# A change to a kernel

A Trainium2 kernel in Tile for eight cores. Each change is traced through the code before it is run; then its result is given, and at the end why.

## The inputs

From the reference program:

~~~python
kernel_name = 'mk_adaln_d1_jaxref_r8_2fb08e'
~~~

The reference program's inputs, by name, type and shape, before any split over the cores:

~~~text
L0_attn_x: bfloat16 [8, 1024, 128]
L0_attn_enc_q: bfloat16 [8, 128, 16]
L0_attn_enc_v: bfloat16 [8, 128, 16]
L0_attn_metric_w1: bfloat16 [128, 64]
L0_attn_metric_b1: bfloat16 [64]
L0_attn_metric_w2: bfloat16 [64, 128]
L0_attn_metric_b2: bfloat16 [128]
L0_attn_base_metric: bfloat16 [8, 16]
L0_attn_hebb_U: bfloat16 [8, 16, 4]
L0_attn_hebb_V: bfloat16 [8, 4, 16]
L0_attn_decoder: bfloat16 [128, 128]
L0_ffn_Wr: bfloat16 [8, 128]
L0_ffn_A: bfloat16 [8, 64, 128]
L0_ffn_Bw: bfloat16 [8, 128, 64]
L0_c: bfloat16 [8, 128]
L0_wmod: bfloat16 [128, 768]
~~~

## The kernel

This version passes the check below. Parts that the changes do not touch are left out, as marked.

~~~python
from contextlib import ExitStack
import numpy as np
import concourse.bass as bass
from concourse import mybir
D = mybir.dt
A = mybir.AluOpType
F = mybir.ActivationFunctionType
X = mybir.AxisListType.X
NH, HD, T, DM = 8, 16, 1024, 128
BIG = 60000.0
SC = 0.25
CHUNKS = ((0, 1, 2), (3,))
def input_shard_spec():
    s = ("core_a", "core_b", "hbm")
    return {"L0_attn_x": (s, None, None), "L0_c": (s, None)}
def _tables():
    p = np.arange(128)
    cols, parts = {}, []
    off = 0
    def add(name, arr):
        nonlocal off
        arr = np.asarray(arr, dtype=np.float64)
        cols[name] = (off, arr.shape[1])
        parts.append(arr)
        off += arr.shape[1]
# ... lines 26 to 29 left out
    add("mask", np.tile(np.concatenate([prev, np.zeros((128, 32)), cur], 1), (1, 4)))
# ... lines 31 to 56 left out
def _layers():
    for p in (1, 2, 4, 8, 16):
        k = p
        while k >= 1:
            yield p, k
            k //= 2
def kernel(tc, ins, outs):
    nc = tc.nc
    V, S, G, P = nc.vector, nc.scalar, nc.gpsimd, nc.tensor
    f16, f32, bf = D.float16, D.float32, D.bfloat16
    out = outs[0]
    big, cols, sm = _tables()
    NB = big.shape[1]
# ... lines 70 to 73 left out
    LNEXP = "natural_log_exp_and_others"
    with ExitStack() as es:
        sb = es.enter_context(tc.sbuf_pool(name="sb", bufs=1))
        pp = ExitStack()
        ps = pp.enter_context(tc.tile_pool(name="ps", bufs=8, space=bass.MemoryType.PSUM, reuse_waits="tile"))
        def bank(dt=f32, name="bk"):
            return ps.tile([128, 512 if dt == f32 else 1024], dt, name=name, tag="bk")
        def tl(shape, dt, name, **kw):
            return sb.tile(shape, dt, name=name, **kw)
# ... lines 83 to 128 left out
        def cst(name):
            o, n = cols[name]
            return cb[:, o:o + n]
        ident = ident_t[:]
        FT = tl([128, 8, 2, 4, 32], f16, "FT")
# ... lines 134 to 146 left out
        ET = mybir.EngineType
# ... lines 148 to 155 left out
        mcol = tl([128, 6], f32, "mcol")
        m1 = tl([128, 2], f32, "m1")
        ca1, cb1 = m1[:, 0:1], m1[:, 1:2]
        sa16 = tl([128, 1], f16, "sa16")
        wq1 = tl([128, 128], f16, "wq1")
        wqc = tl([128, 128], f16, "wqc")
        qrow = tl([128, 128], f16, "qrow")
        st = tl([128, 8, 6], f32, "st")
        mv = tl([128, 8, 2], f32, "mv")
        lv = tl([128, 8], f32, "lv")
        rstd = tl([128, 8], f32, "rstd")
        xT = tl([128, 8, 128], bf, "xT")
        xn = tl([128, 8, 128], f16, "xn")
        hT = tl([128, 64 + T], f16, "hT")
        qt = tl([128, 8, 128], f16, "qt")
        qtm = tl([128, 4, 128], f16, "qtm")
        xc = tl([128, 8, 128], f16, "xc")
        modp = bank(name="modp")
        def bs(k):
            V.bn_stats(st[:, k, :], x8[:, k, :])
        def ba(k):
            V.bn_aggr(mv[:, k, :], st[:, k, :])
        def mkxn(E_, k):
            E_.tensor_scalar(xn[:, k, :], x8[:, k, :], mv[:, k, 0:1], rstd[:, k:k + 1], A.subtract, A.mult)
        G.tensor_copy(wvec[:, 0:1], cs[:, 3:4])
        warm = bank(name="warm")
        sbk = {}
        with tc.manual_schedule(engines={ET.DVE, ET.PE, ET.Activation, ET.Pool}):
            S.activation(ec[:], ccol[:], F.Exp, scale=-1.0)
            def vpz(g):
                G.memset(vp[:, g:g + 8].rearrange("p b h e -> p (b h e)").bitcast(f32), 0.0)
# ... lines 187 to 194 left out
            def xtr(hf):
                xp_ = bank(name="xp_")
                for k in range(4 * hf, 4 * hf + 4):
                    P.matmul(xp_[:, 128 * (k % 4):128 * (k % 4) + 128], lhsT=x8[:, k, :], rhs=ident, start=True, stop=True)
                return xp_
            def xte(hf, xp_):
                S.activation(xT[:, 4 * hf:4 * hf + 4, :], xp_[:].rearrange("p (k n) -> p k n", k=4), F.Copy)
            def rsd(a, b):
                S.activation(lv[:, a:b], mv[:, a:b, 1], F.Ln, bias=cs[:, 1:2])
                S.activation(rstd[:, a:b], lv[:, a:b], F.Exp, scale=-0.5)
            xp0 = xtr(0)
            xte(0, xp0)
            V.tensor_tensor(scol[:], ec[:], ccol[:], A.mult)
            for j in range(2):
                P.matmul(modp[:, j:j + 1], lhsT=wmod[:, 128 * j:128 * j + 128], rhs=scol[:], start=True, stop=True)
            bs(2)
            bs(3)
            ba(2)
            ba(3)
            bs(4)
            V.tensor_scalar(m1[:, 0:1], modp[:, 1:2], 1.0, None, A.add)
            V.tensor_copy(sa16[:], modp[:, 0:1])
            V.tensor_copy(mcol[:, 0:2], modp[:, 0:2])
            bs(5)
            V.tensor_scalar(wq1[:], wqf, ca1, None, A.mult)
            ba(4)
            ba(5)
            rsd(0, 4)
            wqp = bank(name="wqp")
            P.matmul(wqp[:, 128:256], lhsT=sa16[:].to_broadcast([128, 128]), rhs=wqf, start=True, stop=True)
            P.matmul(wqp[:, 0:128], lhsT=cen[:], rhs=wq1[:], start=True, stop=True)
            S.activation(wqc[:], wqp[:, 0:128], F.Copy)
            S.activation(qrow[:], wqp[:, 128:256], F.Copy)
            xp1 = xtr(1)
            xte(1, xp1)
            bs(6)
            bs(7)
            ba(6)
            ba(7)
            rsd(4, 8)
            G.tensor_copy(b1f[:], b1[:])
            G.tensor_scalar(b2s[:], bmr[:].rearrange("o h e -> o (h e)"), 10.0, None, A.mult)
            G.tensor_tensor(b2s[:], b2s[:], b2r[:], A.add)
            G.tensor_copy(bb[:, 0, :], b2s[:])
            bbi = G.tensor_tensor(bb[:, 1, :], b2s[:], bb[:, 0, :], A.subtract)
            mkxn(G, 5)
            pts = []
            for j in range(2):
                pts.append(bank(name="pt"))
                for k in range(4):
                    P.matmul(pts[j][:, 128 * k:128 * k + 128], lhsT=xT[:, 4 * j + k, :], rhs=wqc[:], start=True, stop=True)
            for k in range(5):
                V.scalar_tensor_tensor(qt[:, k, :], pts[k // 4][:, 128 * (k % 4):128 * (k % 4) + 128], rstd[:, k:k + 1], qrow[:], A.mult, A.add)
            for k in range(5, 8):
                S.activation(qtm[:, k - 4, :], pts[1][:, 128 * (k - 4):128 * (k - 4) + 128], F.Copy, scale=rstd[:, k:k + 1])
            S.preload_act_table_set("gelu_and_others")
            V.tensor_scalar(qt[:, 0:5, :], qt[:, 0:5, :], 0.0, None, A.max)
            V.tensor_tensor(qt[:, 5:8, :], qtm[:, 1:4], qrow[:].unsqueeze(1).to_broadcast([128, 3, 128]), A.add)
            V.tensor_scalar(qt[:, 5:8, :], qt[:, 5:8, :], 0.0, None, A.max)
            zp = bank(name="zp")
            for k in range(8):
                P.matmul(zp[:, 0:1], lhsT=qt[:, k, :], rhs=wvec[:], start=(k == 0), stop=(k == 7))
            sig = tl([128, 1], f16, "sig")
            V.tensor_copy(sig[:], zp[:, 0:1])
            P.matmul(zp[0:64, 1:2], lhsT=w1[:], rhs=sig[:], start=True, stop=True)
            gel = tl([64, 1], f16, "gel")
            S.activation(gel[:], zp[0:64, 1:2], F.Gelu, bias=b1f[:])
            S.preload_act_table_set(LNEXP)
            mp = bank(name="mp")
            for j in range(2):
                P.matmul(mp[:, 0:128], lhsT=ones1[:], rhs=bb[:, j, :], start=(j == 0), stop=False)
            P.matmul(mp[:, 0:128], lhsT=gel[:].to_broadcast([64, 128]), rhs=w2[:], start=False, stop=True)
            for j in range(2, 6):
                P.matmul(modp[:, j:j + 1], lhsT=wmod[:, 128 * j:128 * j + 128], rhs=scol[:], start=True, stop=True)
            for k in range(5):
                mkxn(V, k)
            V.tensor_copy(mcol[:, 2:6], modp[:, 2:6])
            V.tensor_scalar(m1[:, 1:2], mcol[:, 4:5], 1.0, None, A.add)
            ua = tl([128, 128], f32, "ua")
            mps = tl([128, 128], f32, "mps")
            u0 = tl([128, 128], f32, "u0")
            V.tensor_copy(mps[:], mp[:, 0:128])
            V.scalar_tensor_tensor(ua[:], mps[:], -1.0, mps[:], A.mult, A.min)
            V.tensor_scalar(u0[:], mps[:], 0.1, 0.0, A.mult, A.max)
            S.activation(ua[:], ua[:], F.Exp, scale=0.1)
            S.activation(ua[:], ua[:], F.Ln, bias=1.0)
            V.tensor_tensor(ua[:], ua[:], u0[:], A.add)
            S.activation(ua[:], ua[:], F.Ln, scale=SC * SC)
            srow = tl([128, 128], f16, "srow")
            srow_ins = S.activation(srow[:], ua[:], F.Exp, scale=0.5)
            for k in (6, 7):
                mkxn(G, k)
            ub = tl([128, 8, 4], f16, "ub")
            G.tensor_tensor(ub[:], hu[:].unsqueeze(1).to_broadcast([128, 8, 4]), cst("m32").rearrange("p (h k) -> p h k", h=8), A.mult)
            g2 = mcol[:, 2:6:3]
            gsg = tl([128, 2], f32, "gsg")
            gab = tl([128, 2], f32, "gab")
            gcol = tl([128, 2], f16, "gcol")
            G.tensor_scalar(gsg[:], g2, -1.0, None, A.mult)
            G.tensor_scalar(gab[:, 1:2], g2[:, 1:2], gsg[:, 1:2], None, A.max)
            G.tensor_scalar(gab[:, 0:1], g2[:, 0:1], gsg[:, 0:1], None, A.max)
            G.tensor_scalar(gab[:], gab[:], 0.25, None, A.max)
            G.tensor_scalar(gsg[:], g2, 0.0, 2.0, A.is_ge, A.mult)
            G.tensor_scalar(gsg[:], gsg[:], -1.0, None, A.add)
            G.tensor_tensor(gcol[:], gsg[:], gab[:], A.mult)
            cps = tl([128, 130], f16, "cps")
            G.tensor_scalar(cps[:, 0:128], cst("cent"), cb1, None, A.mult)
            G.tensor_copy(cps[:, 128:129], mcol[:, 3:4])
            for g in range(8, 32, 8):
                vpz(g)
            for k in range(8):
                G.tensor_scalar(xc[:, k, :], x8[:, k, :], mv[:, k, 0:1], None, A.subtract)
            for hq in range(4):
                sbk[0, hq] = bank(name="sp_")
                P.matmul(sbk[0, hq][:, 0:384], lhsT=ident, rhs=cst("mask"), start=True, stop=False, skip_group_check=True)
            for _ in range(8):
                P.matmul(warm[:], lhsT=ident, rhs=qt[:, 0:4, :].rearrange("p k n -> p (k n)"), start=True, stop=True)
        qc = tl([128, T], f16, "qc")
        gt = tl([128, T], f16, "gt")
# ... lines 314 to 318 left out
        def fmul(a, n):
            bs = slice(a, a + n)
            fq = FT[:, bs].rearrange("p b t q e -> p b (t q) e")
            V.tensor_tensor(fq[:, :, :, 0:16], qt[:, bs, :].rearrange("p b (h e) -> p b h e", e=16), srow[:].rearrange("p (h e) -> p h e", e=16).unsqueeze(1).to_broadcast([128, n, 8, 16]), A.mult)
            S.activation(sq[:, bs], fq[:, :, :, 0:16], F.Square)
        def fred(a, n):
            bs = slice(a, a + n)
            V.tensor_reduce(nn[:, bs], sq[:, bs], X, A.add)
        def fhl(j):
            js = slice(4 * j, 4 * j + 4)
            fq = FT[:, js].rearrange("p b t q e -> p b (t q) e")
            nb_ = nn[:, js].unsqueeze(3).to_broadcast([128, 4, 8, 2])
            V.tensor_copy(fq[:, :, :, 16:20:2], nb_)
            V.tensor_tensor(fq[:, :, :, 17:20:2], nb_, fq[:, :, :, 16:20:2], A.subtract)
        def ftr(u):
            fps[u] = [bank(f16, name="fp") for _ in range(2 if u == 0 else 1)]
            for f_ in fps[u]:
                for b in range(2):
                    for t in range(2):
                        P.transpose(f_[:, 256 * t + 128 * b:256 * t + 128 * b + 128], FT[:, 2 * u + b, t].rearrange("p q e -> p (q e)"), ident)
        def fev(u, kind):
            fv = fps[u][-1 if kind else 0][:, 0:512].rearrange("p (t n) -> p t n", t=2)
            o = 256 * u
            dst = lt[:, :, o:o + 256] if kind else ft[:, :, 64 + o:320 + o]
            sc_, bi_ = cs[:, 4 + 2 * kind:5 + 2 * kind], cs[:, 5 + 2 * kind:6 + 2 * kind]
            if u == 3 or (u == 0 and kind):
                S.activation(dst, fv, F.Identity, bias=bi_, scale=sc_)
            else:
                V.tensor_scalar(dst, fv, sc_, bi_, A.mult, A.add)
        R = [16 * len(c) for c in CHUNKS]
        K = [tl([128, 96, R[c]], f16, f"K{c}") for c in range(2)]
        EE = [tl([128, 96, R[c]], f16, f"EE{c}") for c in range(2)]
        nbuf = [[tl([128, 64, R[c]], f16, f"n{c}{i}") for i in range(2)] for c in range(2)]
        def layer(c, li, rs, src, dst, defer=False):
            ops = []
            def tt(o, a, b, op):
                ops.append(lambda: V.tensor_tensor(o, a, b, op))
            def cp(o, a):
                ops.append(lambda: V.tensor_copy(o, a))
            emit_layer(c, li, rs, src, dst, tt, cp)
            if not defer:
                for f in ops:
                    f()
            return ops
        def emit_layer(c, li, rs, src, dst, tt, cp):
# ... lines 364 to 375 left out
            def fl(ap):
                if len(ap.shape) == 5:
                    return ap.rearrange("p b m k r -> p b m (k r)") if rs == slice(0, R[c]) else ap
                return ap.rearrange("p b k r -> p b (k r)") if rs == slice(0, R[c]) else ap
            for a_, b_, x_, y_ in prs:
                tt(fl(x_), fl(a_), fl(b_), A.min)
                tt(fl(y_), fl(a_), fl(b_), A.max)
            if k != p:
                assert rs == slice(0, R[c])
                n = 2 * p // k
                se = src[:, 0:64, :].rearrange("p (b n k) r -> p b n (k r)", n=n, k=k)
                de = dst[:, 0:64, :].rearrange("p (b n k) r -> p b n (k r)", n=n, k=k)
                cp(de[:, :, 0::n - 1], se[:, :, 0::n - 1])
        LAY = list(_layers())
        def kmin(c, rs):
            V.tensor_tensor(K[c][:, 0:32, rs], K[c][:, 0:32, rs], K[c][:, 64:96, rs], A.min)
        def scores(c, ul):
            u = CHUNKS[c][ul]
            bks = [sbk[u, hq] if (u, hq) in sbk else bank(name="sp_") for hq in range(4)]
            for hq in range(4):
                if (u, hq) in sbk:
                    continue
                P.matmul(bks[hq][:, 0:384], lhsT=ident, rhs=cst("mask"), start=True, stop=False, skip_group_check=True)
            for t in range(2):
                for bpl in range(2):
                    for s in range(4):
                        for hq in range(4):
                            pr = slice(32 * hq, 32 * hq + 32)
                            g = 8 * u + 4 * bpl + s
                            o = 96 * (2 * t + bpl)
                            P.matmul(bks[hq][32 * s:32 * s + 32, o:o + 96], lhsT=lt[pr, t, 32 * g:32 * g + 32], rhs=ft[pr, t, 32 * g:32 * g + 96], start=False, stop=True, skip_group_check=True)
            return bks
        def sevac(c, ul, bks, hqs, E_):
            rs = slice(16 * ul, 16 * ul + 16)
            kv = K[c][:, :, rs].rearrange("p c (b t q) -> p q t b c", t=2, q=4)
            for hq in hqs:
                src = bks[hq][:, 0:384].rearrange("p (t b c) -> p t b c", t=2, b=2)
                if E_ is S:
                    last = S.activation(kv[:, hq], src, F.Relu)
                else:
                    last = V.tensor_scalar(kv[:, hq], src, 0.0, None, A.max)
            return last
        def first(ul):
            rs = slice(16 * ul, 16 * ul + 16)
            kmin(0, rs)
            layer(0, 0, rs, K[0], nbuf[0][0])
        with tc.issue_after(srow_ins.ins), tc.manual_schedule(engines={ET.DVE, ET.PE, ET.Activation}):
# ... lines 423 to 437 left out
            fev(1, 1)
            ftr(2)
            sevac(0, 0, b0, range(4), S)
            b1_ = scores(0, 1)
            ftr(3)
            fev(2, 0)
            fev(2, 1)
            sevac(0, 1, b1_, range(4), S)
            first(0)
            b2_ = scores(0, 2)
            sevac(0, 2, b2_, range(4), S)
            first(1)
            fev(3, 0)
            fev(3, 1)
            layer(0, 1, slice(0, 32), nbuf[0][0], nbuf[0][1])
            first(2)
            layer(0, 1, slice(32, 48), nbuf[0][0], nbuf[0][1])
            b3_ = scores(1, 0)
            last = sevac(1, 0, b3_, range(4), S)
        def expop(c, ul):
            rs = slice(16 * ul, 16 * ul + 16)
            d = tl([128, 64, 16], f32, "dd", tag="dd", bufs=2)
            yield S.activation(d[:], K[c][:, 0:64, rs], F.Ln, bias=cs[:, 0:1], scale=1.0 / (SC * SC))
            yield S.activation(d[:], d[:], F.Exp, scale=0.5)
            S.activation(EE[c][:, 0:64, rs], d[:], F.Exp, scale=-1.0)
            G.tensor_tensor(EE[c][:, 64:96, rs], EE[c][:, 0:32, rs], cst("mc").unsqueeze(2).to_broadcast([128, 32, 16]), A.mult)
            yield G.tensor_tensor(EE[c][:, 0:32, rs], EE[c][:, 0:32, rs], EE[c][:, 64:96, rs], A.subtract)
        st_ = {}
        qsc = tl([128, 8, 8, 16], f16, "qsc")
        def pieces1():
            for hf in range(2):
                tp = bank(f16, name="tp")
                for k in range(4):
                    P.transpose(tp[:, 128 * k:128 * k + 128], xn[:, 4 * hf + k, :], ident)
                S.activation(hT[:, 64 + 512 * hf:64 + 512 * hf + 512], tp[:, 0:512], F.Identity, bias=mcol[:, 0:1], scale=ca1)
                if hf == 0:
                    G.tensor_copy(hT[:, 0:64], hT[:, 64:65].to_broadcast([128, 64]))
                yield
            for hf in range(2):
                tp = bank(f16, name="tp")
                for k in range(4):
                    P.transpose(tp[:, 128 * k:128 * k + 128], qt[:, 4 * hf + k, :], ident)
                S.activation(qc[:, 512 * hf:512 * hf + 512], tp[:, 0:512], F.Copy)
                yield
            for gq in range(8):
                pv = bank(name="pv")
                for b in range(4):
                    g = 4 * gq + b
                    P.matmul(pv[0:96, 128 * b:128 * b + 128], lhsT=hT[:, 32 * g:32 * g + 96], rhs=wvf, start=True, stop=True)
                vv = vp[0:96, 4 * gq:4 * gq + 4].rearrange("p b (a two) (x e) -> p (b a) (two x) e", two=2, x=2)[:, :, 0:4:3, :]
                S.activation(vv, pv[0:96, :].rearrange("p (ba two e) -> p ba two e", two=2, e=16), F.Relu)
                yield
            pb = bank(name="pb")
            fbv = fb[:].rearrange("h (j e) r -> h j (e r)", j=4)
            for j in range(4):
                P.matmul(pb[:, 128 * j:128 * j + 128], lhsT=fbv[:, j, :], rhs=ident, start=True, stop=True)
            S.activation(bt[:], pb[:].rearrange("p (j d) -> p j d", j=4), F.Copy)
            yield
            pa = bank(name="pa")
            for j in range(4):
                P.matmul(pa[:, 128 * j:128 * j + 128], lhsT=fa[:, j, :], rhs=ident, start=True, stop=True)
            S.activation(at[:], pa[:].rearrange("p (j d) -> p j d", j=4), F.Copy)
            yield
            for j in range(4):
                pj = bank(name="pj")
                P.matmul(pj[:, 0:129], lhsT=at[:, j, :], rhs=cps[:, 0:129], start=True, stop=True)
                S.activation(ap_[:, j, 0:129], pj[:, 0:129], F.Copy)
            yield
            for ul in (1, 2, 0):
                yield from expop(0, ul)
            qs = tl([128, T], f16, "qs")
            nqt = bank(name="nqt")
            for j in range(2):
                S.activation(qs[:, 512 * j:512 * j + 512], qc[:, 512 * j:512 * j + 512], F.Square, scale=1.0 / 16)
                for b in range(4 * j, 4 * j + 4):
                    P.matmul(nqt[:, 8 * b:8 * b + 8], lhsT=qs[:, 128 * b:128 * b + 128], rhs=cst("h8"), start=True, stop=True)
                yield
            nqs = tl([128, 64], f32, "nqs")
            S.activation(nqs[:], nqt[:, 0:64], F.Copy)
            rqe = tl([128, 64], f32, "rqe")
            S.activation(rqe[:], nqt[:, 0:64], F.Ln, bias=cs[:, 2:3], scale=256.0)
            S.activation(rqe[:], rqe[:], F.Exp, scale=-0.5)
            G.tensor_scalar(nqs[:], nqs[:], 0.04 / 256, 0.1, A.is_gt, A.mult)
            rqt = tl([128, 8, 8], f16, "rqt")
            G.tensor_tensor(rqt[:].rearrange("p b h -> p (b h)"), rqe[:], nqs[:], A.mult)
            for j in range(2):
                js = slice(4 * j, 4 * j + 4)
                G.tensor_tensor(qsc[:, js], qt[:, js, :].rearrange("p b (h e) -> p b h e", e=16), rqt[:, js].unsqueeze(3).to_broadcast([128, 4, 8, 16]), A.mult)
            yield
        def gtpiece():
            qsT = tl([128, T], f16, "qsT")
            for hf in range(2):
                tp = bank2("xx", f16)
                for k in range(4):
                    P.transpose(tp[:, 128 * k:128 * k + 128], qsc[:, 4 * hf + k].rearrange("p h e -> p (h e)"), ident)
                S.activation(qsT[:, 512 * hf:512 * hf + 512], tp[:, 0:512], F.Copy)
            for j in range(2):
                sl = slice(512 * j, 512 * j + 512)
                hh = bank2("yp")
                P.matmul(hh[:], lhsT=hm[:].rearrange("p h e -> p (h e)"), rhs=qsT[:, sl], start=True, stop=True)
                S.activation(gt[:, sl], hh[:], F.Copy)
        def pieces2():
            yield from expop(1, 0)
        at = tl([128, 4, 128], f16, "at")
        bt = tl([128, 4, 128], f16, "bt")
        ap_ = tl([128, 4, 130], f16, "ap_")
        ut = tl([32, 128], f16, "ut")
        hm0 = tl([128, 16], f32, "hm0")
        hm = tl([128, 8, 16], f16, "hm")
        wrt = tl([128, 8], f16, "wrt")
        wrp = tl([128, 8], f16, "wrp")
        sbwr = tl([1, 8], f32, "sbwr")
        grow = tl([128, 256], f32, "grow")
        ga_r, gb_r = grow[:, 0:128], grow[:, 128:256]
        decg = tl([128, 128], f16, "decg")
        dsum = tl([128, 1], f32, "dsum")
        djk = tl([128, 128], f32, "djk")
        decp = tl([128, 128], f16, "decp")
        q0 = tl([128, 4], f16, "q0")
        n0 = tl([128, 4], f32, "n0")
        o0 = tl([128, 1], f16, "o0")
# ... lines 559 to 562 left out
        pq1 = pieces1()
        def fill(n=1, it=None):
            for _ in range(n):
                next(it or pq1, None)
        def gates1():
            fill(1)
            up = bank(f16, name="up")
            P.transpose(up[0:32, 0:128], ub[:].rearrange("p h k -> p (h k)"), ident)
            S.activation(ut[:], up[0:32, 0:128], F.Copy)
            wrt_p = bank(name="wrt_p")
            P.matmul(wrt_p[:, 0:8], lhsT=wr[:], rhs=ident[0:8, 0:8], start=True, stop=True)
            S.activation(wrt[:], wrt_p[:, 0:8], F.Copy)
            mrow = bank(name="mrow")
            for j in range(2):
                P.matmul(mrow[:, 128 * j:128 * j + 128], lhsT=gcol[:, j:j + 1].to_broadcast([128, 128]), rhs=ident, start=True, stop=True)
            S.activation(grow[:], mrow[:, 0:256], F.Copy)
            G.tensor_tensor(decg[:], dec[:], ga_r, A.mult)
            hp_ = bank(name="hp_")
            P.matmul(hp_[:, 0:16], lhsT=ut[:], rhs=hv[:], start=True, stop=True)
            S.activation(hm0[:], hp_[:, 0:16], F.Copy)
            G.tensor_tensor(hm[:], hm0[:].unsqueeze(1).to_broadcast([128, 8, 16]), cst("hblk").rearrange("p (h e) -> p h e", h=8), A.mult)
            wps = bank(name="wps")
            P.matmul(wps[:, 0:8], lhsT=cps[:, 0:128], rhs=wrt[:], start=True, stop=True)
            P.matmul(wps[0:1, 8:16], lhsT=cps[:, 128:129], rhs=wrt[:], start=True, stop=True)
            S.activation(wrp[:], wps[:, 0:8], F.Copy)
            S.activation(sbwr[:], wps[0:1, 8:16], F.Copy)
            fill(1)
            v0p = bank(name="v0p")
            P.matmul(v0p[:, 0:1], lhsT=wvf, rhs=hT[:, 64:65], start=True, stop=True)
            P.matmul(v0p[:, 1:2], lhsT=wqf, rhs=hT[:, 64:65], start=True, stop=True)
# ... lines 593 to 599 left out
            S.activation(n0[:, 0:2], v0p[:, 2:4], F.Copy)
            S.activation(n0[:, 2:3], n0[:, 2:3], F.Exp, scale=-0.5)
            G.tensor_scalar(n0[:, 0:1], n0[:, 0:1], 0.04 / 256, 0.1, A.is_gt, A.mult)
            G.tensor_tensor(n0[:, 0:1], n0[:, 0:1], n0[:, 1:2], A.mult)
            G.tensor_tensor(n0[:, 0:1], n0[:, 0:1], n0[:, 2:3], A.mult)
            G.tensor_tensor(n0[:, 0:1], n0[:, 0:1], q0[:, 0:1], A.add)
            G.tensor_tensor(o0[:], n0[:, 0:1], q0[:, 1:2], A.mult)
            fill(3)
            P.matmul(v0p[:, 4:5], lhsT=decp[:], rhs=o0[:], start=True, stop=False)
            P.matmul(v0p[:, 4:5], lhsT=xc[:, 0, :], rhs=ident[:, 0:1], start=False, stop=True)
            S.activation(x0s[:], v0p[:, 4:5], F.Square)
            S.activation(x0[:], v0p[:, 4:5], F.Copy)
            fill(1)
            lg = bank(name="lg")
            P.matmul(lg[0:1, 8:9], lhsT=x0s[:], rhs=onesb[:], start=True, stop=True)
            P.matmul(lg[0:1, 0:8], lhsT=x0[:], rhs=wrp[:], start=True, stop=True)
# ... lines 616 to 621 left out
        def gates():
            m8 = tl([1, 8], f32, "m8")
            V.max(m8[:], l1[:])
            msk = tl([1, 8], f32, "msk")
            G.tensor_scalar(msk[:], l1[:], m8[:, 1:2], None, A.is_ge)
            ls = tl([1, 8], f32, "ls")
            G.tensor_scalar(ls[:], l1[:], m8[:, 0:1], None, A.subtract)
            S.activation(ls[:], ls[:], F.Exp)
            fill(1)
            ex = tl([1, 8], f32, "ex")
            G.tensor_tensor(ex[:], ls[:], msk[:], A.mult)
            sm1 = tl([1, 1], f32, "sm1")
            ej = tl([1, 8], f32, "ej")
            S.activation(ej[:], ex[:], F.Copy, accum_out=sm1[:])
            fill(1)
            S.activation(sm1[:], sm1[:], F.Ln)
            S.activation(sm1[:], sm1[:], F.Exp, scale=-1.0)
            gv = tl([1, 8], f16, "gv")
            S.activation(gv[:], ex[:], F.Copy, scale=sm1[:])
            fill(1)
            gp = bank(name="gp")
            for j in range(2):
                P.matmul(gp[:, 0:4], lhsT=hsel[:, j, :], rhs=gv[:, j:8:2], start=(j == 0), stop=(j == 1))
            gc = tl([128, 4], f32, "gc")
            S.activation(gc[:], gp[:, 0:4], F.Copy)
            btg = tl([128, 4, 128], f16, "btg")
            for j in range(4):
                S.activation(btg[:, j, :], bt[:, j, :], F.Copy, scale=gc[:, j:j + 1])
            fill(1)
            m2p = bank(name="m2p")
            for j in range(4):
                P.matmul(m2p[:, 0:128], lhsT=ap_[:, j, 0:128], rhs=btg[:, j, :], start=(j == 0), stop=False)
            P.matmul(m2p[:, 0:128], lhsT=cps[:, 0:128], rhs=ident, start=False, stop=True)
            k2p = bank(name="k2p")
            for j in range(4):
                P.matmul(k2p[0:1, 0:128], lhsT=ap_[:, j, 128:129], rhs=btg[:, j, :], start=(j == 0), stop=False)
            P.matmul(k2p[0:1, 0:128], lhsT=cps[:, 128:129], rhs=ident, start=False, stop=True)
            k2 = tl([1, 128], f16, "k2")
            m2f = tl([128, 128], f32, "m2f")
            S.activation(m2f[:], m2p[:, 0:128], F.Copy)
            G.tensor_tensor(m2c[:], m2f[:], gb_r, A.mult)
            S.activation(k2[:], k2p[0:1, 0:128], F.Copy)
            P.matmul(k2p[:, 128:256], lhsT=ones1[:], rhs=k2[:], start=True, stop=True)
            k2b = tl([128, 128], f32, "k2b")
            fill(1)
            S.activation(k2b[:], k2p[:, 128:256], F.Copy)
            G.tensor_tensor(k2b[:], k2b[:], gb_r, A.mult)
            st_["k2b"] = k2b
        m2c = tl([128, 128], f16, "m2c")
        xk = tl([128, 8, 128], f16, "xk")
        oT = tl([128, T], f16, "oT")
        ob = tl([128, 4, 2, 128], bf, "ob")
        W = [tl([128, R[c] // 4, 96, 4], f16, f"W{c}") for c in range(2)]
        thr = [tl([128, R[c]], f16, f"thr{c}") for c in range(2)]
        def net(c):
# ... lines 677 to 679 left out
            for li, (p, k) in enumerate(LAY):
                dst = nbuf[c][bi]
                bi ^= 1
                if not (li < 2 and c == 0):
                    ops += layer(c, li, slice(0, Rr), cur, dst, True)
                cur = dst
            f0 = nbuf[c][bi]
            ops.append(lambda: V.tensor_tensor(f0[:, 0:32, :], cur[:, 0:32, :], cur[:, 32:64, :][:, ::-1, :], A.min))
            ops.append(lambda: V.tensor_tensor(f0[:, 32:48, :], f0[:, 0:16, :], f0[:, 16:32, :], A.max))
            ops.append(lambda: V.tensor_tensor(f0[:, 48:56, :], f0[:, 32:40, :], f0[:, 40:48, :], A.max))
            ops.append(lambda: V.tensor_reduce(thr[c][:], f0[:, 48:56, :].rearrange("p c r -> p r c"), X, A.max))
            ops.append(lambda: V.tensor_tensor(cur[:], K[c][:, 0:64, :], thr[c][:].unsqueeze(1).to_broadcast([128, 64, Rr]), A.is_le))
            return ops, cur
        def wmul(E_, c, M, rs):
            def b4(ap):
                return ap.rearrange("p c (b r) -> p c b r", r=4)
            wv_ = W[c][:, rs.start // 4:rs.stop // 4].rearrange("p b c r -> p c b r")
            E_.tensor_tensor(wv_[:, 0:64], b4(M[:, :, rs]), b4(EE[c][:, 0:64, rs]), A.mult)
            E_.tensor_tensor(wv_[:, 64:96], b4(M[:, 0:32, rs]), b4(EE[c][:, 64:96, rs]), A.mult)
        def ties(M):
            ct = tl([128, 32, 8], f16, "ct")
            mr = M[:, :, 0:8]
            G.tensor_tensor(ct[:], mr[:, 0:32], mr[:, 32:64], A.add)
            n = 16
            while n:
                G.tensor_tensor(ct[:, 0:n], ct[:, 0:n], ct[:, n:2 * n], A.add)
                n //= 2
            eq = tl([128, 8], f16, "eq")
            G.tensor_tensor(eq[:], K[0][:, 32, 0:8], thr[0][:, 0:8], A.subtract)
            G.tensor_scalar(eq[:], eq[:], 0.0, None, A.is_equal)
            G.tensor_scalar(ct[:, 0], ct[:, 0], -32.0, None, A.add)
            G.tensor_tensor(eq[:], eq[:], ct[:, 0], A.mult)
            G.tensor_tensor(eq[:], eq[:], EE[0][:, 32, 0:8], A.mult)
            wt0 = W[0][:, 0:2, 32, :]
            G.tensor_tensor(wt0, wt0, eq[:].rearrange("p (b r) -> p b r", r=4), A.subtract)
        evs = [tl([128, 8, 256], bf, f"ev{u}") for u in range(4)]
        ps2 = None
        def bank2(tag, dt=f32, bufs=2, name=None):
            return ps2.tile([128, 512 if dt == f32 else 1024], dt, name=name or tag, tag=tag, bufs=bufs)
        def Tr(u, g):
            c, ul = (0, u) if u < 3 else (1, 0)
            if g == 0:
                st_["wt", u] = tl([96, 16, 128], f16, "wt", bufs=2)
            wt = st_["wt", u]
            tp = bank2("wtp", f16)
            for r in range(8):
                P.transpose(tp[0:96, 128 * r:128 * r + 128], W[c][:, 4 * ul + 2 * g + r // 4, :, r % 4], ident)
            src = tp[0:96, :].rearrange("p (r t) -> p r t", r=8)
            S.activation(wt[:, 8 * g:8 * g + 8, :], src, F.Copy)
        def Dn(u):
            wt = st_["wt", u]
            dc = bank2("dc")
            dn, cx = dc[:, 0:256], dc[:, 256:512]
            for h in range(NH):
                hp, h2 = h // 2, h % 2
                P.matmul(dn[32 * hp:32 * hp + 32, :].rearrange("p (b t) -> p b t", b=2), lhsT=cst("onesd")[0:96, 32 * h2:32 * h2 + 32], rhs=wt[:, h:16:8, :], start=(h2 == 0), stop=(h2 == 1))
            for bpl in range(2):
                for s in range(4):
                    g = 8 * u + 4 * bpl + s
                    o = 128 * bpl + 32 * s
                    for h2 in range(2):
                        for hp in range(4):
                            h = 2 * hp + h2
                            P.matmul(cx[32 * hp:32 * hp + 32, o:o + 32], lhsT=vp[0:96, g, h, :], rhs=wt[:, 8 * bpl + h, 32 * s:32 * s + 32], start=(h2 == 0), stop=(h2 == 1), skip_group_check=True)
            rc = tl([128, 256], f32, "rc", bufs=2)
            S.activation(rc[:], dn, F.Ln, bias=cs[:, 0:1])
            S.activation(rc[:], rc[:], F.Exp, scale=-1.0)
            st_["cx", u], st_["rc", u] = cx, rc
        def Rr_(u):
            tsl = slice(256 * u, 256 * u + 256)
            E_ = V if u == 3 else G
            t1 = tl([128, 256], f16, "t1", bufs=2)
            V.tensor_tensor(t1[:], st_["cx", u], st_["rc", u][:], A.mult)
            E_.tensor_tensor(t1[:], t1[:], gt[:, tsl], A.add)
            E_.tensor_tensor(oT[:, tsl], t1[:], qc[:, tsl], A.mult)
        def Xs(u):
            tsl = slice(256 * u, 256 * u + 256)
            xx = bank2("xx")
            xtp, x1p = xx[:, 0:256], xx[:, 256:512]
            P.matmul(xtp, lhsT=decp[:], rhs=oT[:, tsl], start=True, stop=False, skip_group_check=True)
            for k in range(2):
                P.matmul(xx[:, 128 * k:128 * k + 128], lhsT=xc[:, 2 * u + k, :], rhs=ident, start=False, stop=True, skip_group_check=True)
            for k in range(2):
                o = slice(256 + 128 * k, 256 + 128 * k + 128)
                P.matmul(xx[:, o], lhsT=oT[:, 256 * u + k:256 * u + 256:2], rhs=decg[:], start=True, stop=False, skip_group_check=True)
                P.matmul(xx[:, o], lhsT=ident, rhs=xk[:, 2 * u + k, :], start=False, stop=True, skip_group_check=True)
            x1T = tl([128, 256], f16, "x1T", bufs=2)
            x1s = tl([128, 256], bf, "x1s", bufs=2)
            S.activation(x1s[:], xtp, F.Square)
            if u == 3:
                V.tensor_copy(x1T[:], xtp)
            else:
                S.activation(x1T[:], xtp, F.Copy)
            st_["x", u] = (x1T, x1s, x1p)
        def Vs(u):
            x1T, x1s, x1p = st_["x", u]
            yp = bank2("yp")
            for k in range(2):
                P.matmul(yp[:, 256 + k:257 + k], lhsT=x1s[:, k:256:2], rhs=onesb[:], start=True, stop=True)
            rs = tl([128, 2], f32, "rs", bufs=2)
            for k in range(2):
                P.matmul(yp[:, 128 * k:128 * k + 128], lhsT=x1T[:, k:256:2], rhs=m2c[:], start=True, stop=True)
            S.activation(rs[:], yp[:, 256:258], F.Ln, bias=cs[:, 1:2], scale=1.0 / 128)
            S.activation(rs[:], rs[:], F.Exp, scale=-0.5)
            ys = tl([128, 2, 128], f32, "ys", bufs=2)
            if u == 3:
                S.activation(ys[:], x1p.rearrange("p (k d) -> p k d", k=2), F.Copy)
                for k in range(2):
                    V.scalar_tensor_tensor(ob[:, u, k, :], yp[:, 128 * k:128 * k + 128], rs[:, k:k + 1], ys[:, k, :], A.mult, A.add)
            else:
                for k in range(2):
                    S.activation(ys[:, k, :], yp[:, 128 * k:128 * k + 128], F.Copy, scale=rs[:, k:k + 1])
                st_["y", u] = (ys, x1p)
        def Ob(u):
            ys, x1p = st_["y", u]
            V.tensor_tensor(ob[:, u].rearrange("p k d -> p (k d)"), ys[:].rearrange("p k d -> p (k d)"), x1p, A.add)
        def send(u):
            rs = cc.sems[u]
            cc.remote_dma_broadcast_einops(evs[u][:], ob[:, u].rearrange("p k d -> p (k d)"), remote_sem=rs, repeat="R p f -> S p R f")
            cc.wait_inc(rs, 16, acquire=[evs[u][:]])
            o_ = out[:, 256 * u:256 * u + 256, :].rearrange("r (p k) d -> p r (k d)", k=2)
            nc.sync.dma_start(out=o_[:, 0:4], in_=evs[u][:, 0:4, :])
            nc.sync.dma_start(out=o_[:, 4:8], in_=evs[u][:, 4:8, :])
        def TrB(hb):
            if hb == 0:
                st_["wt", 3] = tl([96, 16, 128], f16, "wt", bufs=2)
            wt = st_["wt", 3]
            tp = bank2("wtp", f16)
            for r in range(8):
                P.transpose(tp[0:96, 128 * r:128 * r + 128], W[1][:, 2 * hb + r // 4, :, r % 4], ident)
            src = tp[0:96, :].rearrange("p (r t) -> p r t", r=8)
            V.tensor_copy(wt[:, 8 * hb:8 * hb + 5, :], src[:, 0:5])
            S.activation(wt[:, 8 * hb + 5:8 * hb + 8, :], src[:, 5:8], F.Copy)
        def DnB(hb):
            wt = st_["wt", 3]
            dc = bank2("dc")
            dn, cx = dc[:, 0:128], dc[:, 128:256]
            for h in range(NH):
                hp, h2 = h // 2, h % 2
                P.matmul(dn[32 * hp:32 * hp + 32, :], lhsT=cst("onesd")[0:96, 32 * h2:32 * h2 + 32], rhs=wt[:, 8 * hb + h, :], start=(h2 == 0), stop=(h2 == 1))
            for s in range(4):
                g = 24 + 4 * hb + s
                for h2 in range(2):
                    for hp in range(4):
                        h = 2 * hp + h2
                        P.matmul(cx[32 * hp:32 * hp + 32, 32 * s:32 * s + 32], lhsT=vp[0:96, g, h, :], rhs=wt[:, 8 * hb + h, 32 * s:32 * s + 32], start=(h2 == 0), stop=(h2 == 1), skip_group_check=True)
            rc = tl([128, 128], f32, f"rcB{hb}")
            S.activation(rc[:], dn, F.Ln, bias=cs[:, 0:1])
            S.activation(rc[:], rc[:], F.Exp, scale=-1.0)
            st_["cx", 3, hb], st_["rc", 3, hb] = cx, rc
        def RB(hb):
            tsl = slice(768 + 128 * hb, 896 + 128 * hb)
            t1 = tl([128, 128], f16, f"t1B{hb}")
            V.tensor_tensor(t1[:], st_["cx", 3, hb], st_["rc", 3, hb][:], A.mult)
            V.tensor_tensor(t1[:], t1[:], gt[:, tsl], A.add)
            V.tensor_tensor(oT[:, tsl], t1[:], qc[:, tsl], A.mult)
        def XB(hb):
            t0 = 768 + 128 * hb
            ph = slice(64 * hb, 64 * hb + 64)
            xx = bank2("xx")
            P.matmul(xx[:, 0:128], lhsT=decp[:], rhs=oT[:, t0:t0 + 128], start=True, stop=False, skip_group_check=True)
            P.matmul(xx[:, 0:128], lhsT=xc[:, 6 + hb, :], rhs=ident, start=False, stop=True, skip_group_check=True)
            x1T = tl([128, 128], f16, f"x1TB{hb}")
            x1s = tl([128, 128], bf, f"x1sB{hb}")
            S.activation(x1s[:], xx[:, 0:128], F.Square)
            V.tensor_copy(x1T[:], xx[:, 0:128])
            st_["x", 3, hb] = (x1T, x1s)
        def VB(hb):
            x1T, x1s = st_["x", 3, hb]
            t0 = 768 + 128 * hb
            ph = slice(64 * hb, 64 * hb + 64)
            yp = bank2("yp")
            xp = bank2("dc")
            for k in range(2):
                o = slice(128 * k, 128 * k + 128)
                P.matmul(xp[ph, o], lhsT=oT[:, t0 + k:t0 + 128:2], rhs=decg[:], start=True, stop=False)
                P.matmul(xp[ph, o], lhsT=ident[:, ph], rhs=xk[:, 6 + k, :], start=False, stop=True)
# ... lines 857 to 862 left out
            S.activation(rs[ph, :], yp[ph, 256:258], F.Ln, bias=cs[ph, 1:2], scale=1.0 / 128)
            S.activation(rs[ph, :], rs[ph, :], F.Exp, scale=-0.5)
            S.activation(ys[ph, :], xp[ph, 0:256], F.Copy)
            for k in range(2):
                V.scalar_tensor_tensor(ob[ph, 3, k, :], yp[ph, 128 * k:128 * k + 128], rs[ph, k:k + 1], ys[ph, 128 * k:128 * k + 128], A.mult, A.add)
        def sendB(hb):
            ph = slice(64 * hb, 64 * hb + 64)
            rs = cc.sems[3 + hb]
            cc.remote_dma_broadcast_einops(evs[3][ph], ob[ph, 3].rearrange("p k d -> p (k d)"), remote_sem=rs, repeat="R p f -> S p R f")
            cc.wait_inc(rs, 16, acquire=[evs[3][ph]])
            o_ = out[:, 768:1024, :].rearrange("r (p k) d -> p r (k d)", k=2)
            nc.sync.dma_start(out=o_[ph], in_=evs[3][ph])
        def background():
            with tc.issue_after(l1i.ins):
                for ul in range(3):
                    expo(0, ul)
        opsA, MA = net(0)
        opsB, MB = net(1)
        with tc.manual_schedule(engines={ET.DVE, ET.PE, ET.Activation, ET.Pool}):
            gates1()
            for i, f in enumerate(opsA):
                if i == 14:
                    gates()
                    kmin(1, slice(0, 16))
                    fill(100)
                f()
        pp.close()
        ps2 = es.enter_context(tc.tile_pool(name="ps2", bufs=1, space=bass.MemoryType.PSUM, reuse_waits="tile"))
        cc = es.enter_context(tc.collective(replica_groups=[list(range(8))], shared_outs=[e_[:] for e_ in evs], sems=5))
        nb = [0]
        def dve(n):
            for f in opsB[nb[0]:nb[0] + n]:
                f()
            nb[0] += n
        with tc.manual_schedule(engines={ET.DVE, ET.PE, ET.Activation, ET.Pool}):
            for ul in (1, 2, 0):
                wmul(V, 0, MA, slice(16 * ul, 16 * ul + 16))
            ties(MA)
            p2 = pieces2()
            def mkxk(j):
                G.tensor_tensor(xk[:, 4 * j:4 * j + 4, :], xb[:, 4 * j:4 * j + 4, :], st_["k2b"][:].unsqueeze(1).to_broadcast([128, 4, 128]), A.add)
            mkxk(0)
            Tr(1, 0)
            Tr(1, 1)
            Dn(1)
            gtpiece()
            Tr(2, 0)
            Tr(2, 1)
            Dn(2)
            Tr(0, 0)
            dve(11)
            Rr_(1)
            mkxk(1)
            Tr(0, 1)
            Xs(1)
            fill(1, p2)
            Dn(0)
            dve(11)
            Rr_(2)
            Vs(1)
            fill(1, p2)
            dve(9)
            Rr_(0)
            Ob(1)
            send(1)
            Xs(2)
            Vs(2)
            fill(1, p2)
            dve(7)
            Ob(2)
            send(2)
            Xs(0)
            Vs(0)
            dve(8)
            Ob(0)
            send(0)
            dve(100)
            wmul(V, 1, MB, slice(0, 8))
            wmul(V, 1, MB, slice(8, 16))
            TrB(0)
            TrB(1)
            DnB(0)
            DnB(1)
            RB(0)
            RB(1)
            XB(0)
            XB(1)
            VB(0)
            sendB(0)
            VB(1)
            sendB(1)
~~~

## The check

Each version is built for the chip and then run in the instruction-level simulator with its race detector on. The run must end, and the outputs must be finite and agree with the reference within bounds. A version can fail by a data race, a semaphore race, a deadlock, NaN or inf, wrong values, a read of memory that it has not written, or a refusal by the build. The simulator fills memory that was never written with NaN and refuses most reads of bytes that still belong to an earlier tile. Tile gives a tile its slot at its first write; tiles of one tag take their slots in the order in which the code first writes them, while other ready work may be reordered; a deadlock over slots is found when the kernel is built.

## Change 1, to the kernel above

~~~diff
--- before.py
+++ after.py
@@ -238,15 +238,16 @@
             G.tensor_copy(bb[:, 0, :], b2s[:])
             bbi = G.tensor_tensor(bb[:, 1, :], b2s[:], bb[:, 0, :], A.subtract)
             mkxn(G, 5)
-            pts = []
-            for j in range(2):
-                pts.append(bank(name="pt"))
-                for k in range(4):
-                    P.matmul(pts[j][:, 128 * k:128 * k + 128], lhsT=xT[:, 4 * j + k, :], rhs=wqc[:], start=True, stop=True)
+            pts = {}
+            for k0, k1 in ((0, 4), (4, 5), (5, 8)):
+                pt = bank(name="pt")
+                for k in range(k0, k1):
+                    pts[k] = pt[:, 128 * (k - k0):128 * (k - k0) + 128]
+                    P.matmul(pts[k], lhsT=xT[:, k, :], rhs=wqc[:], start=True, stop=True)
             for k in range(5):
-                V.scalar_tensor_tensor(qt[:, k, :], pts[k // 4][:, 128 * (k % 4):128 * (k % 4) + 128], rstd[:, k:k + 1], qrow[:], A.mult, A.add)
+                V.scalar_tensor_tensor(qt[:, k, :], pts[k], rstd[:, k:k + 1], qrow[:], A.mult, A.add)
             for k in range(5, 8):
-                S.activation(qtm[:, k - 4, :], pts[1][:, 128 * (k - 4):128 * (k - 4) + 128], F.Copy, scale=rstd[:, k:k + 1])
+                S.activation(qtm[:, k - 4, :], pts[k], F.Copy, scale=rstd[:, k:k + 1])
             S.preload_act_table_set("gelu_and_others")
             V.tensor_scalar(qt[:, 0:5, :], qt[:, 0:5, :], 0.0, None, A.max)
             V.tensor_tensor(qt[:, 5:8, :], qtm[:, 1:4], qrow[:].unsqueeze(1).to_broadcast([128, 3, 128]), A.add)
@@ -266,16 +267,17 @@
             P.matmul(mp[:, 0:128], lhsT=gel[:].to_broadcast([64, 128]), rhs=w2[:], start=False, stop=True)
             for j in range(2, 6):
                 P.matmul(modp[:, j:j + 1], lhsT=wmod[:, 128 * j:128 * j + 128], rhs=scol[:], start=True, stop=True)
-            for k in range(5):
+            for k in range(3):
                 mkxn(V, k)
-            V.tensor_copy(mcol[:, 2:6], modp[:, 2:6])
-            V.tensor_scalar(m1[:, 1:2], mcol[:, 4:5], 1.0, None, A.add)
             ua = tl([128, 128], f32, "ua")
             mps = tl([128, 128], f32, "mps")
             u0 = tl([128, 128], f32, "u0")
             V.tensor_copy(mps[:], mp[:, 0:128])
             V.scalar_tensor_tensor(ua[:], mps[:], -1.0, mps[:], A.mult, A.min)
             V.tensor_scalar(u0[:], mps[:], 0.1, 0.0, A.mult, A.max)
+            V.tensor_copy(mcol[:, 2:6], modp[:, 2:6])
+            mkxn(V, 3)
+            V.tensor_scalar(m1[:, 1:2], mcol[:, 4:5], 1.0, None, A.add)
             S.activation(ua[:], ua[:], F.Exp, scale=0.1)
             S.activation(ua[:], ua[:], F.Ln, bias=1.0)
             V.tensor_tensor(ua[:], ua[:], u0[:], A.add)
@@ -459,9 +461,12 @@
             d = tl([128, 64, 16], f32, "dd", tag="dd", bufs=2)
             yield S.activation(d[:], K[c][:, 0:64, rs], F.Ln, bias=cs[:, 0:1], scale=1.0 / (SC * SC))
             yield S.activation(d[:], d[:], F.Exp, scale=0.5)
-            S.activation(EE[c][:, 0:64, rs], d[:], F.Exp, scale=-1.0)
+            yield S.activation(EE[c][:, 0:64, rs], d[:], F.Exp, scale=-1.0)
+            if c == 0:
+                esplit(c, rs)
+        def esplit(c, rs):
             G.tensor_tensor(EE[c][:, 64:96, rs], EE[c][:, 0:32, rs], cst("mc").unsqueeze(2).to_broadcast([128, 32, 16]), A.mult)
-            yield G.tensor_tensor(EE[c][:, 0:32, rs], EE[c][:, 0:32, rs], EE[c][:, 64:96, rs], A.subtract)
+            G.tensor_tensor(EE[c][:, 0:32, rs], EE[c][:, 0:32, rs], EE[c][:, 64:96, rs], A.subtract)
         st_ = {}
         qsc = tl([128, 8, 8, 16], f16, "qsc")
         def pieces1():
@@ -524,13 +529,14 @@
                 js = slice(4 * j, 4 * j + 4)
                 G.tensor_tensor(qsc[:, js], qt[:, js, :].rearrange("p b (h e) -> p b h e", e=16), rqt[:, js].unsqueeze(3).to_broadcast([128, 4, 8, 16]), A.mult)
             yield
-        def gtpiece():
-            qsT = tl([128, T], f16, "qsT")
+        qsT = tl([128, T], f16, "qsT")
+        def gtT():
             for hf in range(2):
                 tp = bank2("xx", f16)
                 for k in range(4):
                     P.transpose(tp[:, 128 * k:128 * k + 128], qsc[:, 4 * hf + k].rearrange("p h e -> p (h e)"), ident)
                 S.activation(qsT[:, 512 * hf:512 * hf + 512], tp[:, 0:512], F.Copy)
+        def gtH():
             for j in range(2):
                 sl = slice(512 * j, 512 * j + 512)
                 hh = bank2("yp")
@@ -741,10 +747,13 @@
                         for hp in range(4):
                             h = 2 * hp + h2
                             P.matmul(cx[32 * hp:32 * hp + 32, o:o + 32], lhsT=vp[0:96, g, h, :], rhs=wt[:, 8 * bpl + h, 32 * s:32 * s + 32], start=(h2 == 0), stop=(h2 == 1), skip_group_check=True)
+            st_["cx", u], st_["dn", u] = cx, dn
+        def rcS(u):
+            dn = st_["dn", u]
             rc = tl([128, 256], f32, "rc", bufs=2)
             S.activation(rc[:], dn, F.Ln, bias=cs[:, 0:1])
             S.activation(rc[:], rc[:], F.Exp, scale=-1.0)
-            st_["cx", u], st_["rc", u] = cx, rc
+            st_["rc", u] = rc
         def Rr_(u):
             tsl = slice(256 * u, 256 * u + 256)
             E_ = V if u == 3 else G
@@ -885,6 +894,7 @@
                     gates()
                     kmin(1, slice(0, 16))
                     fill(100)
+                    fill(100, pieces2())
                 f()
         pp.close()
         ps2 = es.enter_context(tc.tile_pool(name="ps2", bufs=1, space=bass.MemoryType.PSUM, reuse_waits="tile"))
@@ -898,40 +908,42 @@
             for ul in (1, 2, 0):
                 wmul(V, 0, MA, slice(16 * ul, 16 * ul + 16))
             ties(MA)
-            p2 = pieces2()
             def mkxk(j):
                 G.tensor_tensor(xk[:, 4 * j:4 * j + 4, :], xb[:, 4 * j:4 * j + 4, :], st_["k2b"][:].unsqueeze(1).to_broadcast([128, 4, 128]), A.add)
             mkxk(0)
             Tr(1, 0)
             Tr(1, 1)
+            gtT()
             Dn(1)
-            gtpiece()
+            rcS(1)
+            gtH()
             Tr(2, 0)
             Tr(2, 1)
             Dn(2)
-            Tr(0, 0)
             dve(11)
             Rr_(1)
+            Tr(0, 0)
+            rcS(2)
             mkxk(1)
+            esplit(1, slice(0, 16))
+            Xs(1)
             Tr(0, 1)
-            Xs(1)
-            fill(1, p2)
-            Dn(0)
-            dve(11)
+            dve(15)
             Rr_(2)
             Vs(1)
-            fill(1, p2)
-            dve(9)
-            Rr_(0)
+            Dn(0)
+            rcS(0)
+            dve(3)
             Ob(1)
             send(1)
             Xs(2)
+            dve(5)
+            Rr_(0)
             Vs(2)
-            fill(1, p2)
-            dve(7)
+            Xs(0)
+            dve(6)
             Ob(2)
             send(2)
-            Xs(0)
             Vs(0)
             dve(8)
             Ob(0)
~~~

### Trace

1. Hunks in order.
 - a: `pts` becomes a dict over three `bk` banks (k 0-3, 4, 5-7) instead of two.
 - b: `mkxn(V, k)` runs `range(3)` instead of `range(5)`; `mcol[:, 2:6]`, a single `mkxn(V, 3)` and `m1[:, 1:2]` move behind the `mps`/`ua`/`u0` operations.
 - c: `expop` gains a yield; its two Pool operations become `esplit`, called inside for c = 0 only.
 - d: `gtpiece` splits into `gtT` (tag `xx`) and `gtH` (tag `yp`); `qsT` is made outside.
 - e: the tail of `Dn` becomes `rcS`, passing `st_["dn", u]`.
 - f: `fill(100, pieces2())` moves into the first phase.
 - g: the second phase is reordered, with new `dve` counts.

2. Hunk a, contents. Does each reader get its own columns? For k = 0..3 `pts[k]` is columns 128k of the first bank; k = 4 is columns 0:128 of the second; k = 5, 6, 7 are columns 0, 128, 256 of the third. Every matmul has `start=True, stop=True`, each covering a finished 128-column group. The PSUM page of the Trainium skill says that a first matmul clears bits, not data, so earlier columns of the bank stay. VectorE now reads banks one and two, ScalarE only bank three, each a legal PSUM reader.

3. Hunk a, slots. Can the extra bank starve the eight? First writes run xp0, modp, wqp, xp1, pt, pt, pt, zp, mp, then four `sp_`; `warm` is counted as held throughout. At the third pt eight tiles have been used: xp0, modp, warm, wqp, xp1, pt, pt, pt. zp takes xp0's slot after `xte(0, xp0)`, mp takes one freed by `qrow` or `xte(1, xp1)`. The `sp_` banks need slots freed by xp1, modp, the pts, zp or mp; their readers (`xT`, `mcol`, `qt`, `qtm`, `sig`, `gel`, `mps`) depend only on PE work earlier in the order. No cycle.

4. Hunk b, order. `mps` reads `mp`, whose last matmul is issued before `modp` columns 2..5. `V.tensor_copy(mcol[:, 2:6], modp[:, 2:6])` still precedes the Pool readers `g2`, `cps` in code and `m1[:, 1:2]`, which reads `mcol[:, 4:5]` after it. `ua` is written by VectorE before the ScalarE Exp. Dependencies follow the tile accesses; this closes.

5. Hunk b, coverage. Which k get `xn`? Before: Pool `mkxn(G, 5)`, VectorE 0,1,2,3,4, Pool `for k in (6, 7)`: all eight. After: Pool 5; VectorE `range(3)` gives 0, 1, 2; then `mkxn(V, 3)`; Pool 6, 7. The set is {0,1,2,3,5,6,7}. Is k = 4 written anywhere else? No other hunk calls `mkxn` or names `xn`. The printed kernel writes `xn` only through `mkxn`, and its only printed calls are those listed. The omitted lines are unchanged; a second write of block 4 there would have been redundant in the passing version, and nothing printed shows one.

6. Who reads `xn[:, 4, :]`? `pieces1` runs `P.transpose(tp[:, 128 * k:128 * k + 128], xn[:, 4 * hf + k, :], ident)`. Trips: hf = 0 reads blocks 0..3, all written; hf = 1, k = 0 reads block 4; k = 3 reads block 7. `xn` is a plain tile of the `bufs=1` pool `sb` with its own default tag, so nothing earlier supplies those 128 columns (256 bytes per partition). The read is reached on the second `fill`, within `gates1()`.

7. Where does it go? The transpose fills `tp` columns 0:128; ScalarE writes `hT[:, 576:704]` with an affine of it, so NaN stays NaN. `pv` for the groups whose 96-column windows touch 576:704 then multiplies it, and `vp`, `cx`, `t1`, `oT` and the output rows of u = 2 (with neighbours) follow. No later line rewrites those columns of `hT`.

8. Hunks c and f. Is EE[1] complete before use? `fill(100, pieces2())` emits Ln, Exp, Exp after `kmin(1, slice(0, 16))`, so K[1] is final. `esplit(1, slice(0, 16))` then writes EE[1][:, 64:96] and 0:32 before `wmul(V, 1, MB, ...)`. For c = 0 each `esplit` runs when the generator is resumed; `fill(100)` exhausts `pq1`, and `wmul(V, 0, ...)` and `ties` come later. The extra yields lie after the `ap_` piece, so fills that feed `bt` and `ap_` keep their positions.

9. Hunks d, e and g, slots of two.
 - `xx`: gtT a, b; Xs(1) a; Xs(2) b; Xs(0) a after `Ob(1)`, which precedes it; XB(0) b after `Ob(2)`; XB(1) a after `Ob(0)`.
 - `yp`: gtH a, b; Vs(1) a; Vs(2) b; Vs(0) a after the ScalarE reads of Vs(1).
 - `dc`: Dn(1) a, Dn(2) b, Dn(0) a after `rcS(1)` and `Rr_(1)`.
 - `rc`: rcS(0) follows the VectorE read in `Rr_(1)`.
 - `wt`: Tr(0, 0) reuses u = 1's slot after Dn(1).
 No engine waits on a later entry of its own order.

10. Further g checks. `Rr_(1)` needs `gt` from `gtH`, issued earlier; `qsT` is written by `gtT` before `gtH` reads it. The `dve` cuts are 11, 15, 3, 5, 6, 8, then 100, which would take any rest. The `send` calls keep their order 1, 2, 0, with unchanged semaphores `cc.sems[u]`.

11. Weighing. Slots, tags, semaphores and moved operations all close. One fault remains, certain on every schedule: block 4 of `xn` has no writer while the hf = 1 transpose reads it. The first event is that read of never-written SBUF bytes; the NaN with which the simulator fills them is its consequence, so a report as NaN is the next most likely form. The forecast is a failure by the unwritten read.

Verdict before the run: it reads memory that it has not written, or goes out of bounds (chance of passing: 4 in 100).

### Result

The version produced NaN or inf.

~~~text
concourse.bass_interp.WorkerFailure: Worker process crashed during simulation: 1 (exit code 1), 2 (exit code 1), 3 (exit code 1), 4 (exit code 1), 5 (exit code 1), 6 (exit code 1), 7 (exit code 1), 8 (exit code 1)
Worker 1 raised bass_rust.NonfiniteError: tp_790 has 16384 nan elements, 25%
(The other workers' errors are in this exception's `raised`, and on stderr.)
~~~

## Trying a fix

Steps 5 and 6 found it: block 4 of `xn` has no writer. `tp_790` is a `tp` bank of `pieces1`; its 16384 NaN elements are 128 × 128, one transposed block, and 25% of the 128 × 512 elements in `tp[:, 0:512]`. A repair must supply block 4 of `xn`; `mkxn(V, 4)` beside `mkxn(V, 3)` keeps the move.

~~~diff
--- before.py
+++ after.py
@@ -278,4 +278,5 @@
             V.tensor_copy(mcol[:, 2:6], modp[:, 2:6])
             mkxn(V, 3)
+            mkxn(V, 4)
             V.tensor_scalar(m1[:, 1:2], mcol[:, 4:5], 1.0, None, A.add)
             S.activation(ua[:], ua[:], F.Exp, scale=0.1)
~~~

All eight blocks of `xn` are again written before `pieces1` transposes them. `mv` and `rstd` for block 4 are ready earlier, from `ba(4)` and `rsd(4, 8)`, and the added operation takes no new tile, bank or semaphore. The remaining risk is a fault in the reordered second phase that the early NaN hid; steps 8 to 10 found none, so a pass is expected. Chance of passing: 94 in 100.

The patched version passed the check.

The pass confirms the missing writer, and the patch cures it: VectorE now computes block 4 before the transpose. It was not run on a chip. It leaves block 4 on VectorE, ahead of `m1[:, 1:2]` and the add into `ua`. The Pool loop `for k in (6, 7)` is another place to mend. The pass covers the other hunks only together; none was tested alone.

## Why change 1 failed

The deciding rule, that memory never written is filled with NaN, comes from the check's description; the missing writer comes from the code. Before the change, `for k in range(5): mkxn(V, k)` supplied block 4, and Pool's 5, 6 and 7 completed the eight.

On a chip (not run) there would be harm: the printed code never computes block 4, so leftover SBUF bytes would pass through `hT` and `vp` into the output.

The trace in hindsight. The forecast of a failure and of its cause was right; the form that the verdict named, an unwritten read, was not the one reported. Step 5 decided it, and step 6 finds the reader. Step 11 ranked the unwritten read first and NaN as its consequence; the message shows the NaN form, at `tp`, with no refusal at the read of `xn`. The counts hold on recount: the hf = 1 pass is the second `fill`, and `hT[:, 576:704]` is 64 + 512 onward. Steps 1 and 8 are wrong about yields: `expop` has three before and three after, since one moves from the last Pool operation to the third activation, so there are no extra yields; the conclusion that the fills keep their positions stands. Step 7's "with neighbours" is also wrong: the windows that touch 576:704 are those of g = 16 to 21, all in u = 2. Step 3's slots assume `warm` is held throughout, a cautious guess. The slot and tag doubts of steps 3 and 9 were settled when change 1 was built; the patched version settles the order doubts of step 10 for the simulator only.

To carry over. When a loop over blocks is split between engines or places, list the block indices that every remaining call writes and compare the union with the indices that the readers take.
